# Unrolled group pipeline, with start-up work (weight splitting, second stack fill) moved from the first step into the c-is-None step

A Trainium2 kernel in raw Bass, reviewed for correctness before it was run.

## The reference

~~~python
import numpy as np
import jax
import jax.numpy as jnp
def _softmax(x, axis=-1):
    return jax.nn.softmax(x, axis=axis)
def _gelu(x):
    return jax.nn.gelu(x, approximate=True)
def _silu(x):
    return jax.nn.silu(x)
def _sigmoid(x):
    return jax.nn.sigmoid(x)
def _layernorm(x, axis=-1, eps=1e-05):
    m = jnp.mean(x, axis=axis, keepdims=True)
    v = jnp.var(x, axis=axis, keepdims=True)
    return (x - m) / jnp.sqrt(v + eps)
def _scatter_add(tgt, idx, src, axis=0):
    return tgt.at[idx].add(src)
def _segment_sum(src, seg, n):
    return jax.ops.segment_sum(src, seg, n)
kernel_name = 'mk_xattn_seq_d1_seqx_r8_062081'
def setup_inputs(seed: int=0):
    np.random.seed(seed)
    _w = jnp.asarray
    def _rec_inputs():
        import jax
        import jax.numpy as jnp
        _rk = jax.random.key(seed)
        x = 7.22e-05 + 1 * jax.random.normal(jax.random.fold_in(_rk, 1), (32, 64, 256), jnp.float32)
        _lenS = 64 - jax.random.randint(jax.random.fold_in(_rk, 7), (32,), 0, max(1, 64 // 4) + 1, jnp.int32)
        _lenS2 = 64 - jax.random.randint(jax.random.fold_in(_rk, 8), (32,), 0, max(1, 64 // 4) + 1, jnp.int32)
        _ctx_2048P = jax.random.normal(jax.random.fold_in(_rk, 11), (32, 16, 256), jnp.float32)
        _ctx_2048c = jax.random.dirichlet(jax.random.fold_in(_rk, 511), 0.3 * jnp.ones((16,), jnp.float32), (32, 64))
        _ctx_2048t = jnp.einsum('bsk,bkd->bsd', _ctx_2048c, _ctx_2048P)
        _ctx_2048t = _ctx_2048t * jax.lax.rsqrt(jnp.mean(jnp.square(_ctx_2048t)) + 1e-12) * 0.953939
        ctx_2048 = 2.81802e-05 + 1.00001 * (_ctx_2048t + 0.3 * jax.random.normal(jax.random.fold_in(_rk, 611), (32, 64, 256), jnp.float32))
        _validS = jnp.arange(64)[None, :] < _lenS[:, None]
        _validS2 = jnp.arange(64)[None, :] < _lenS2[:, None]
        _causal = jnp.tril(jnp.ones((64, 64), dtype=bool))
        mask_BxS2_bf1 = jnp.ones((32, 64), dtype=bool)
        return (x, ctx_2048, mask_BxS2_bf1)
    x, ctx_2048, mask_BxS2_bf1 = _rec_inputs()
    def _L0_xattn_setup():
        import jax, jax.numpy as jnp
        import numpy as np
        D = 256
        H = 16
        HD = D // H
        INNER = 4 * D
        EPS = 1e-05
        def layer_norm(x, w, b):
            mu = jnp.mean(x, axis=-1, keepdims=True)
            var = jnp.mean(jnp.square(x - mu), axis=-1, keepdims=True)
            return (x - mu) * jax.lax.rsqrt(var + EPS) * w + b
        key = jax.random.key(seed)
        ks = jax.random.split(key, 12)
        B, LQ, LK = (4, 128, 256)
        std = 0.02
        inp = {'hidden_states': jax.random.normal(ks[0], (B, LQ, D), jnp.float32), 'encoder_hidden_states': jax.random.normal(ks[1], (B, LK, D), jnp.float32), 'encoder_attention_mask': jnp.ones((B, LK), dtype=bool), 'ln1_w': jnp.ones((D,), jnp.float32), 'ln1_b': jnp.zeros((D,), jnp.float32), 'q_w': jax.random.normal(ks[2], (D, D), jnp.float32) * std, 'q_b': jnp.zeros((D,), jnp.float32), 'k_w': jax.random.normal(ks[3], (D, D), jnp.float32) * std, 'k_b': jnp.zeros((D,), jnp.float32), 'v_w': jax.random.normal(ks[4], (D, D), jnp.float32) * std, 'v_b': jnp.zeros((D,), jnp.float32), 'cproj_w': jax.random.normal(ks[5], (D, D), jnp.float32) * std, 'cproj_b': jnp.zeros((D,), jnp.float32), 'ln2_w': jnp.ones((D,), jnp.float32), 'ln2_b': jnp.zeros((D,), jnp.float32), 'fc_w': jax.random.normal(ks[6], (D, INNER), jnp.float32) * std, 'fc_b': jnp.zeros((INNER,), jnp.float32), 'proj_w': jax.random.normal(ks[7], (INNER, D), jnp.float32) * std, 'proj_b': jnp.zeros((D,), jnp.float32)}
        return inp
    _L0_xattn_all = _L0_xattn_setup()
    _L0_xattn_in = {k: v for k, v in _L0_xattn_all.items() if k in ('ln1_w', 'ln1_b', 'q_w', 'q_b', 'k_w', 'k_b', 'v_w', 'v_b', 'cproj_w', 'cproj_b', 'ln2_w', 'ln2_b', 'fc_w', 'fc_b', 'proj_w', 'proj_b')}
    del _L0_xattn_all
    return {'x': x, 'ctx_2048': ctx_2048, 'mask_BxS2_bf1': mask_BxS2_bf1, 'L0_xattn_ln1_w': _L0_xattn_in['ln1_w'], 'L0_xattn_ln1_b': _L0_xattn_in['ln1_b'], 'L0_xattn_q_w': _L0_xattn_in['q_w'], 'L0_xattn_q_b': _L0_xattn_in['q_b'], 'L0_xattn_k_w': _L0_xattn_in['k_w'], 'L0_xattn_k_b': _L0_xattn_in['k_b'], 'L0_xattn_v_w': _L0_xattn_in['v_w'], 'L0_xattn_v_b': _L0_xattn_in['v_b'], 'L0_xattn_cproj_w': _L0_xattn_in['cproj_w'], 'L0_xattn_cproj_b': _L0_xattn_in['cproj_b'], 'L0_xattn_ln2_w': _L0_xattn_in['ln2_w'], 'L0_xattn_ln2_b': _L0_xattn_in['ln2_b'], 'L0_xattn_fc_w': _L0_xattn_in['fc_w'], 'L0_xattn_fc_b': _L0_xattn_in['fc_b'], 'L0_xattn_proj_w': _L0_xattn_in['proj_w'], 'L0_xattn_proj_b': _L0_xattn_in['proj_b']}
def reference(x, ctx_2048, mask_BxS2_bf1, L0_xattn_ln1_w, L0_xattn_ln1_b, L0_xattn_q_w, L0_xattn_q_b, L0_xattn_k_w, L0_xattn_k_b, L0_xattn_v_w, L0_xattn_v_b, L0_xattn_cproj_w, L0_xattn_cproj_b, L0_xattn_ln2_w, L0_xattn_ln2_b, L0_xattn_fc_w, L0_xattn_fc_b, L0_xattn_proj_w, L0_xattn_proj_b):
    import jax
    import jax.numpy as jnp
    def _L0_xattn_ref(hidden_states, encoder_hidden_states, encoder_attention_mask, ln1_w, ln1_b, q_w, q_b, k_w, k_b, v_w, v_b, cproj_w, cproj_b, ln2_w, ln2_b, fc_w, fc_b, proj_w, proj_b):
        import jax, jax.numpy as jnp
        import numpy as np
        D = 256
        H = 16
        HD = D // H
        INNER = 4 * D
        EPS = 1e-05
        def layer_norm(x, w, b):
            mu = jnp.mean(x, axis=-1, keepdims=True)
            var = jnp.mean(jnp.square(x - mu), axis=-1, keepdims=True)
            return (x - mu) * jax.lax.rsqrt(var + EPS) * w + b
        B, LQ, _ = hidden_states.shape
        LK = encoder_hidden_states.shape[1]
        residual = hidden_states
        x = layer_norm(hidden_states, ln1_w, ln1_b)
        q = (x @ q_w + q_b).reshape(B, LQ, H, HD).transpose(0, 2, 1, 3)
        k = (encoder_hidden_states @ k_w + k_b).reshape(B, LK, H, HD).transpose(0, 2, 1, 3)
        v = (encoder_hidden_states @ v_w + v_b).reshape(B, LK, H, HD).transpose(0, 2, 1, 3)
        scale = 1.0 / np.sqrt(HD).astype(np.float32)
        scores = jnp.einsum('bhqd,bhkd->bhqk', q, k) * scale
        mask = encoder_attention_mask[:, None, None, :]
        mask_value = jnp.finfo(scores.dtype).min
        scores = jnp.where(mask, scores, mask_value)
        attn = jax.nn.softmax(scores, axis=-1)
        out = jnp.einsum('bhqk,bhkd->bhqd', attn, v)
        out = out.transpose(0, 2, 1, 3).reshape(B, LQ, D)
        out = out @ cproj_w + cproj_b
        hidden = out + residual
        residual = hidden
        y = layer_norm(hidden, ln2_w, ln2_b)
        y = jax.nn.gelu(y @ fc_w + fc_b, approximate=True)
        y = y @ proj_w + proj_b
        return residual + y
    x = _L0_xattn_ref(x, ctx_2048, mask_BxS2_bf1, L0_xattn_ln1_w, L0_xattn_ln1_b, L0_xattn_q_w, L0_xattn_q_b, L0_xattn_k_w, L0_xattn_k_b, L0_xattn_v_w, L0_xattn_v_b, L0_xattn_cproj_w, L0_xattn_cproj_b, L0_xattn_ln2_w, L0_xattn_ln2_b, L0_xattn_fc_w, L0_xattn_fc_b, L0_xattn_proj_w, L0_xattn_proj_b)
    return x
_drawn_inputs = setup_inputs
def setup_inputs(seed=0):
    import zlib
    import numpy as np
    out = dict(_drawn_inputs(seed))
    spreads = {'L0_xattn_ln1_w': (1.0, 0.6),
     'L0_xattn_ln1_b': (0.0, 0.8),
     'L0_xattn_q_b': (0.0, 0.8),
     'L0_xattn_k_b': (0.0, 0.8),
     'L0_xattn_v_b': (0.0, 0.1),
     'L0_xattn_cproj_b': (0.0, 0.1),
     'L0_xattn_ln2_w': (1.0, 0.6),
     'L0_xattn_ln2_b': (0.0, 0.734),
     'L0_xattn_fc_b': (0.0, 0.1),
     'L0_xattn_proj_b': (0.0, 0.1)}
    factors = {'L0_xattn_q_w': 8.0, 'L0_xattn_k_w': 8.0}
    for name, (base, spread) in spreads.items():
        noise = np.random.default_rng([zlib.crc32(name.encode()), seed]).standard_normal(out[name].shape)
        drawn = base * np.exp(spread * noise) if base else spread * noise
        out[name] = jnp.asarray(drawn.astype(out[name].dtype))
    for name, factor in factors.items():
        out[name] = (out[name] * factor).astype(out[name].dtype)
    return out
~~~

## The kernel before

This version passed the check below.

Parts that the change does not touch are left out, as marked.

~~~python
from contextlib import ExitStack
import numpy as np
import concourse.bass as bass
from concourse import mybir
F32 = mybir.dt.float32
F32R = mybir.dt.float32r
BF16 = mybir.dt.bfloat16
U8 = mybir.dt.uint8
ALU = mybir.AluOpType
ACT = mybir.ActivationFunctionType
AX = mybir.AxisListType
P = 128
B, S, D, H = 32, 64, 256, 16
HD = D // H
INNER = 4 * D
N = B * S
KC = D // P
MB = INNER // P
GT = 256
TT = GT // P
G = N // GT
BG = GT // S
HP = H // 2
EPS = 1e-5
SCALE = 1.0 / float(np.sqrt(np.float32(HD)))
MASKED = -(2.0 ** 100)
PARTS = 3
Q_SLOTS = (0, 0, 0, 1, 1, 2)
K_SLOTS = (0, 1, 2, 0, 1, 0)
MASK_ROW = HD * len(Q_SLOTS)
LOADS_Q = len(Q_SLOTS)
LOADS_K = len(K_SLOTS) + 1
FC_CHUNKS = MB // 2
LOOPED = True
PAIR_OF_ONES = float(np.array([0x3F803F80], np.uint32).view(np.float32)[0])
COLS = {"ln1_w": 0, "ln1_b": 2, "q_b": 4, "k_b": 6, "v_b": 8, "ln2_w": 10, "ln2_b": 12, "fc_b": 14}
N_COLS = 14 + MB
def head_pos(h):
    return (h % 8) * 2 + h // 8
class Group:
    def __init__(self, j, c):
        self.j, self.c = j, c
        self.slot = c % 2
    def count(self, per_group, k=0):
        const = per_group * self.c + k
        if isinstance(self.j, int):
            return 2 * per_group * self.j + const
        return self.j * (2 * per_group) + const
    def loads(self, per_load, before=0):
        const = per_load * (self.c // 2 + 1 - before)
        if isinstance(self.j, int):
            return per_load * self.j + const
# ... lines 53 to 55 left out
def wait(eng, sem, value):
    if isinstance(value, int) and value <= 0:
        return
    eng.wait_ge(sem, value)
def build(nc, x, ctx_t, mask, cols, cproj_b, proj_b, q_w, k_w, v_w, cproj_w, fc_w, proj_w, out):
# ... lines 61 to 64 left out
    with ExitStack() as stack:
        def sb(name, shape, dt=F32):
            return stack.enter_context(nc.sbuf_tensor(name, shape, dt))
        def psum(name, shape, dt=F32):
            return stack.enter_context(nc.psum_tensor(name, shape, dt))
        def sem(name):
            return stack.enter_context(nc.semaphore(name))
        names = ("q", "k", "v", "c")
        w_raw = {n: sb(f"w_raw_{n}", [P, KC, D]) for n in names}
        w_hi = {n: sb(f"w_hi_{n}", [P, KC, D], F32R) for n in names}
        w_lo = {n: sb(f"w_lo_{n}", [P, KC, D], F32R) for n in names}
# ... lines 76 to 224 left out
        def set_stack(eng, s, stacks, word):
            eng.memset(stacks[s][MASK_ROW:P, :, :].rearrange("p h t -> p (h t)").bitcast(F32), word) \
               .then_inc(stacks_set[s], 1)
        def first_full(c):
            return c.c == 0 and isinstance(c.j, int)
        def mlp_out(t, last):
# ... lines 231 to 246 left out
        def _(sp):
# ... lines 248 to 264 left out
            def first_step(a):
# ... lines 266 to 269 left out
                stack_q(a)
            def step(a, b, c, ahead=True):
                if a is not None:
                    if c is None:
# ... lines 274 to 296 left out
            def load_w(name, dst, w):
                sp.dma_start(dst[:], w.rearrange("(k p) n -> p k n", p=P)).then_inc(w_loaded[name], 16)
            load_ctx(Group(0, 0))
            load_w("k", w_raw["k"], k_w)
            load_x(Group(0, 0))
            load_w("v", w_raw["v"], v_w)
            sp.dma_start(col[:], cols[:, :]).then_inc(col_loaded, 16)
            load_w("q", w_raw["q"], q_w)
            sp.dma_start(mask_u8[:], mask.rearrange("(a n) -> a n", a=1)).then_inc(mask_loaded, 16)
# ... lines 306 to 327 left out
        def _(pool):
# ... lines 329 to 331 left out
            gp.memset(power[:], -0.5)
            pool.wait_ge(idents_zeroed, 2)
            for t in (ident, ident_b):
                gp.affine_select(out=t[:], in_=t[:], compare_op=ALU.not_equal, fill=1.0, base=0,
                                 pattern=[[-1, P]], channel_multiplier=1).then_inc(idents_ready, 1)
            def set_select():
                gp.memset(select[:], 0.0).then_inc(select_set, 1)
                for k in range(PARTS):
                    pool.wait_ge(select_set, 1 + k)
                    gp.affine_select(out=select[:], in_=select[:], compare_op=ALU.not_equal, fill=1.0, base=-H * k,
                                     pattern=[[-2, HP], [-1, 2], [0, S]], channel_multiplier=1) \
                      .then_inc(select_set, 1)
            def rest_of_ctx(a):
                pool.wait_ge(ctx_loaded[a.slot], a.loads(16))
                wait(pool, v_made, a.count(1))
                pool.wait_ge(ctx_high, a.count(1, 1))
                gp.tensor_tensor(ctx_lo[:], ctx_in[a.slot][:], ctx_hi[:].bitcast(F32),
                                 ALU.subtract).then_inc(ctx_split, 1)
            def scale_1(a):
                pool.wait_ge(var1_made, a.count(1, 1))
                wait(pool, z_made, a.count(1))
                gp.tensor_tensor(rs1[:], ve1[:], power[:], ALU.pow).then_inc(rs1_made, 1)
            def x_and_bias(a):
                pool.wait_ge(x_loaded[a.slot], a.loads(16))
                wait(pool, hid_made, a.count(2, -2))
                gp.tensor_tensor(xb[a.slot][:], x_in[a.slot][:],
                                 c_bias[:].unsqueeze(1).broadcast_to([P, TT, D]), ALU.add).then_inc(xb_made, 1)
            def set_stacks(s, before):
                pool.wait_ge(before, 1)
                set_stack(gp, s, k_stack, 0.0)
                set_stack(gp, s, q_stack, PAIR_OF_ONES)
                pool.wait_ge(stacks_set[s], 2)
            def first_step(a):
                set_select()
                pool.wait_ge(idents_ready, 2)
                scale_1(a)
                set_stacks(0, rs1_made)
                gp.memset(v_bd[0][:], 0.0).then_inc(v_zeroed, 1)
                third(a, "k", k_second, k_stacked, 16 * LOADS_K, k_third)
                gp.memset(v_bd[1][:], 0.0).then_inc(v_zeroed, 1)
                third(a, "q", q_second, q_stacked, 16 * LOADS_Q, q_third)
                set_stacks(1, q_third)
            def step(a, b, c):
                if a is not None:
                    rest_of_ctx(a)
                    scale_1(a)
                if c is None:
                    pool.wait_ge(bias_ready, 2)
                    x_and_bias(b)
                if c is not None:
                    if b is not None:
                        row_scale(c, 1)
                    keep_hidden(c, 0)
                    keep_hidden(c, 1)
                if a is not None:
                    third(a, "k", k_second, k_stacked, 16 * LOADS_K, k_third)
                    x_and_bias(a)
                if b is not None and c is not None:
                    rest_of_o(b, 0)
                if a is not None:
                    third(a, "q", q_second, q_stacked, 16 * LOADS_Q, q_third)
                if b is not None:
                    if c is None:
                        rest_of_o(b, 0)
                    rest_of_o(b, 1)
                    row_scale(b, 0)
                if b is not None and a is None:
                    row_scale(b, 1)
            def third(g, n, second, stacked, per_load, made):
                pool.wait_ge(second, g.count(1, 1))
                before = Group(g.j, g.c - 1)
                if not (isinstance(g.j, int) and g.c == 0):
                    wait(pool, stacked[before.slot], before.loads(per_load))
                gp.tensor_tensor(part[n, 2][:], rest[n][:], part[n, 1][:], ALU.subtract).then_inc(made, 1)
            def row_scale(g, p):
                pool.wait_ge(var2_made, g.count(2, p + 1))
                gp.tensor_tensor(rs2[:, p:p + 1], ve2[:, p:p + 1], power[:, 0:1], ALU.pow).then_inc(rs2_made, 1)
            def keep_hidden(g, p):
                pool.wait_ge(hid_made, g.count(2, p + 1))
                if p == 0:
                    wait(pool, y_made, g.count(1, -1))
                gp.tensor_tensor(hb[g.slot][:, p, :], hid[:, p, :], pb_rows[:], ALU.add).then_inc(hb_made, 1)
            def rest_of_o(g, p):
                pool.wait_ge(o_high, g.count(2, p + 1))
                wait(pool, projected, g.count(2, p))
                gp.tensor_tensor(o_lo[:], o[:], o_hi[:].bitcast(F32), ALU.subtract).then_inc(o_split, 1)
            run_steps(pool, first_step, step)
        @block.scalar
        def _(act):
# ... lines 421 to 423 left out
            def lead(g, n, made, bank, bias, stacked, per_load, first):
                act.wait_ge(made, g.count(1, 1))
                before = Group(g.j, g.c - 1)
                if not (isinstance(g.j, int) and g.c == 0):
                    wait(act, stacked[before.slot], before.loads(per_load))
                for m in range(KC):
                    last = sc.activation(part[n, 0][:, m, :], bank[:, m, :], ACT.Identity, bias=bias[:, m:m + 1])
                last.then_inc(first, 1)
            def second(g, n, left, made):
                act.wait_ge(left, g.count(1, 1))
                sc.copy(part[n, 1][:], rest[n][:]).then_inc(made, 1)
            def keep_maxima(g, p):
                act.wait_ge(n_turned, g.count(2, p + 1))
                wait(act, shifted, g.count(4, 2 * p))
                sc.copy(n_t[:], n_t_ps).then_inc(n_kept, 1)
            def exp(g, p):
                wait(act, weighed, g.count(2, p - 1))
                for s in range(2):
                    act.wait_ge(shifted, g.count(4, 2 * p + s + 1))
                    sc.activation(probs[p][:, 4 * s:4 * s + 4, :, :],
                                  scores[:, s, :].rearrange("p (h b q) -> p h b q", h=4, b=2),
                                  ACT.Exp, scale=SCALE).then_inc(exped, 1)
            def o_lead(g, p):
                act.wait_ge(o_made, g.count(2, p + 1))
                wait(act, projected, g.count(2, p))
                sc.copy(o_hi[:], o[:]).then_inc(o_high, 1)
            def chunk(g, m):
                act.wait_ge(fc_made, g.count(4, m + 1))
# ... lines 452 to 454 left out
                last.then_inc(gelued, 1)
            def high(dst, src, count):
                sc.copy(dst[:], src[:]).then_inc(count, 1)
            def high_of_ctx(a):
                act.wait_ge(ctx_loaded[a.slot], a.loads(16))
                wait(act, v_made, a.count(1))
                high(ctx_hi, ctx_in[a.slot], ctx_high)
            def keep_even_v(a, zeroed=False):
                act.wait_ge(v_made, a.count(1, 1))
                if zeroed:
                    act.wait_ge(v_zeroed, 2)
                wait(act, weighed, a.count(2, -2))
                for par in range(2):
                    last = sc.copy(
                        v_bd[a.slot][S * par:S * par + S, :, :, par, :]
                        .rearrange("p (t b) h d -> p t b h d", b=2)[:, :, 0, :, :],
                        bank6[0:S, :, :].rearrange("p t (h w d) -> p t h w d", w=2, d=HD)[:, :, :, par, :])
                last.then_inc(v_even_kept, 1)
            def high_of_z(a):
                act.wait_ge(z_turned, a.count(1, 1))
                wait(act, q_made, a.count(1))
                high(z_hi, bank1, z_high)
            def lead_k(a):
                lead(a, "k", k_made, bank0, col[:, COLS["k_b"]:COLS["k_b"] + KC], k_stacked, 16 * LOADS_K, k_lead)
            def lead_q(a):
                lead(a, "q", q_made, bank1, q_bias, q_stacked, 16 * LOADS_Q, q_lead)
            def first_step(a):
                act.wait_ge(w_loaded["k"], 16)
                high(w_hi["k"], w_raw["k"], w_high)
                high_of_ctx(a)
                act.wait_ge(w_loaded["q"], 16)
                act.wait_ge(col_loaded, 16)
                for k in range(KC):
                    w1 = col[:, COLS["ln1_w"] + k:COLS["ln1_w"] + k + 1]
                    last = sc.activation(w_hi["q"][:, k, :], w_raw["q"][:, k, :], ACT.Copy, scale=w1)
                last.then_inc(w_high, 1)
                act.wait_ge(w_loaded["v"], 16)
                high(w_hi["v"], w_raw["v"], w_high)
                high_of_z(a)
                lead_k(a)
                second(a, "k", k_left, k_second)
                act.wait_ge(bias_ready, 1)
                lead_q(a)
                second(a, "q", q_left, q_second)
                keep_even_v(a, zeroed=True)
                act.wait_ge(w_loaded["c"], 16)
                high(w_hi["c"], w_raw["c"], w_high)
                act.wait_ge(w_loaded["fc"], 16)
                for k in range(KC):
                    w2 = col[:, COLS["ln2_w"] + k:COLS["ln2_w"] + k + 1]
                    sc.activation(fc_hi[:, k, :], fc_raw[:, k, :], ACT.Copy, scale=w2).then_inc(w_high, 1)
                act.wait_ge(idents_ready, 2)
            def step(a, b, c):
                if a is not None:
                    high_of_ctx(a)
                if b is not None:
                    fetch_table(ACT.Exp)
                if c is None:
                    act.wait_ge(w_loaded["proj"], 16)
                    high(proj_hi, proj_raw, w_high)
                    lead_k(a)
                if b is not None:
                    keep_maxima(b, 0)
                if a is not None and c is not None:
                    lead_k(a)
                if b is not None:
                    exp(b, 0)
                if a is not None:
                    high_of_z(a)
                    second(a, "k", k_left, k_second)
                if c is None:
                    lead_q(a)
                if b is not None:
                    keep_maxima(b, 1)
                if c is None:
                    second(a, "q", q_left, q_second)
                if c is not None:
                    act.wait_ge(z2_turned, c.count(1, 1))
                    wait(act, fc_made, c.count(4))
                    high(z2_hi, bank0, z2_high)
                if b is not None:
                    exp(b, 1)
                if c is not None:
                    fetch_table(ACT.Gelu_apprx_tanh)
                if a is not None:
                    keep_even_v(a, zeroed=c is None)
                if a is not None and c is not None:
                    lead_q(a)
                if c is not None:
                    if first_full(c):
                        act.wait_ge(bias_ready, 3)
                    chunk(c, 0)
                if a is not None and c is not None:
                    second(a, "q", q_left, q_second)
                if b is not None:
# ... lines 550 to 559 left out
        def _(dve):
            ve = nc.vector
            def rest_of_w(name, count):
                dve.wait_ge(w_high, count)
                ve.tensor_tensor(w_lo[name][:], w_raw[name][:], w_hi[name][:].bitcast(F32),
                                 ALU.subtract).then_inc(w_split, 1)
            def carry_wait():
                ve.memset(wait_carrier[:], 0.0)
            def maxima(g, p):
                dve.wait_ge(scored, g.count(2, p + 1))
                ve.reduce_max(mx[:], scores[:, :, :].rearrange("p s (h k) -> p (s h) k", k=S),
                              AX.X).then_inc(maxed, 1)
                dve.wait_ge(maxed, g.count(2, p + 1))
                wait(dve, n_turned, g.count(2, p))
                ve.tensor_scalar(n_parts[:, 0, :], mx[:], -1.0, None, ALU.mult).then_inc(n_lead, 1)
                dve.wait_ge(n_lead, g.count(2, p + 1))
                ve.scalar_tensor_tensor(n_rest[:], mx[:], -1.0, n_parts[:, 0, :],
                                        ALU.mult, ALU.subtract).then_inc(n_left, 1)
                dve.wait_ge(n_left, g.count(2, p + 1))
                ve.tensor_copy(n_parts[:, 1, :], n_rest[:]).then_inc(n_second, 1)
                dve.wait_ge(n_second, g.count(2, p + 1))
                ve.tensor_tensor(n_parts[:, 2, :], n_rest[:], n_parts[:, 1, :], ALU.subtract).then_inc(n_split, 1)
            def hidden(g, p):
                bank = (bank1, bank5)[p]
                dve.wait_ge(projected, g.count(2, p + 1))
                dve.wait_ge(xb_made, g.count(1, 1))
                wait(dve, hb_made, g.count(2, p - 1))
                ve.tensor_tensor(hid[:, p, :], bank[:, 0, :], xb[g.slot][:, p, :], ALU.add).then_inc(hid_made, 1)
                dve.wait_ge(hid_made, g.count(2, p + 1))
                ve.bn_stats(st2[:, p, :], hid[:, p, :]).then_inc(st2_made, 1)
# ... lines 590 to 592 left out
                dve.wait_ge(mv2_made, g.count(2, p + 1))
                ve.tensor_scalar(ve2[:, p:p + 1], mv2[:, p, 1:2], EPS, None, ALU.add).then_inc(var2_made, 1)
            def normal2(g, p):
                dve.wait_ge(rs2_made, g.count(2, p + 1))
                wait(dve, z2_turned, g.count(1))
                ve.tensor_scalar(z2[:, p, :], hid[:, p, :], mv2[:, p, 0:1], rs2[:, p:p + 1],
                                 ALU.subtract, ALU.mult).then_inc(z2_made, 1)
            def left(g, n, lead, bank, bias, second, rest_made):
                dve.wait_ge(lead, g.count(1, 1))
# ... lines 602 to 606 left out
            def outputs(g, p):
# ... lines 608 to 610 left out
                wait(dve, o_split, g.count(2, p))
                ve.tensor_tensor(o[:], bank7[:, 0, :, :], recip[:], ALU.mult).then_inc(o_made, 1)
            def parts_of(g, m):
                dve.wait_ge(gelued, g.count(4, m + 1))
# ... lines 615 to 617 left out
                ve.tensor_tensor(g_lo[:, 2 * m:2 * m + 2, :], gelu[:, 2 * m:2 * m + 2, :],
                                 g_hi[:, 2 * m:2 * m + 2, :].bitcast(F32), ALU.subtract).then_inc(g_split, 1)
            def stats1(a):
                dve.wait_ge(x_loaded[a.slot], a.loads(16))
# ... lines 622 to 624 left out
            def variance1(a):
# ... lines 626 to 630 left out
                dve.wait_ge(mv1_made, a.count(1, 1))
                ve.tensor_scalar(ve1[:], mv1[:, :, 1], EPS, None, ALU.add).then_inc(var1_made, 1)
            def normal1(a):
                dve.wait_ge(rs1_made, a.count(1, 1))
                wait(dve, z_turned, a.count(1))
                for t in range(TT):
# ... lines 637 to 652 left out
            def rest_of_z(a):
                dve.wait_ge(z_high, a.count(1, 1))
                wait(dve, q_made, a.count(1))
                ve.tensor_tensor(z_lo[:], bank1[:], z_hi[:].bitcast(F32), ALU.subtract).then_inc(z_split, 1)
            def first_step(a):
                rest_of_w("k", 1)
                dve.wait_ge(ctx_high, 1)
                ve.tensor_tensor(ctx_lo[:], ctx_in[0][:], ctx_hi[:].bitcast(F32), ALU.subtract).then_inc(ctx_split, 1)
                stats1(a)
                variance1(a)
                dve.wait_ge(col_loaded, 16)
                ve.tensor_copy(vb_rep[:], col[:, COLS["v_b"]:COLS["v_b"] + KC].unsqueeze(2)
                               .broadcast_to([P, KC, P])).then_inc(vb_repeated, 1)
                ve.memset(ones_bd[:], 0.0).then_inc(ones_zeroed, 1)
# ... lines 667 to 669 left out
                normal1(a)
                dve.wait_ge(w_high, 2)
                for k in range(KC):
                    w1 = col[:, COLS["ln1_w"] + k:COLS["ln1_w"] + k + 1]
                    last = ve.scalar_tensor_tensor(w_lo["q"][:, k, :], w_raw["q"][:, k, :], w1,
                                                   w_hi["q"][:, k, :].bitcast(F32), ALU.mult, ALU.subtract)
                last.then_inc(w_split, 1)
                dve.wait_ge(mask_loaded, 16)
                ve.tensor_scalar(mask_row[:], mask_u8[:], 1.0, -MASKED, ALU.subtract,
                                 ALU.mult).then_inc(mask_ready, 1)
                rest_of_z(a)
                left_k(a)
                rest_of_w("v", 3)
                dve.wait_ge(bias_summed, 1)
                ve.tensor_tensor(q_bias[:], bank7[:, 0, 0, 0:KC], col[:, COLS["q_b"]:COLS["q_b"] + KC],
                                 ALU.add).then_inc(bias_ready, 1)
                left_q(a)
                dve.wait_ge(v_zeroed, 2)
                keep_odd_v(a)
                dve.wait_ge(bias_summed, 2)
                dve.wait_ge(rows_loaded, 32)
                ve.tensor_tensor(c_bias[:], bank5[:, 0, :], cb_rows[:], ALU.add).then_inc(bias_ready, 1)
                rest_of_w("c", 4)
                for k in range(KC):
                    w2 = col[:, COLS["ln2_w"] + k:COLS["ln2_w"] + k + 1]
                    dve.wait_ge(w_high, 5 + k)
                    ve.scalar_tensor_tensor(fc_lo[:, k, :], fc_raw[:, k, :], w2, fc_hi[:, k, :].bitcast(F32),
                                            ALU.mult, ALU.subtract).then_inc(w_split, 1)
            def step(a, b, c):
                if a is not None:
                    stats1(a)
                if c is None or first_full(c):
                    maxima(b, 0)
                if a is not None:
                    variance1(a)
                if c is not None and b is not None:
                    hidden(c, 1)
                if a is not None:
                    normal1(a)
                if c is not None and b is not None:
                    normal2(c, 1)
                if a is not None:
                    left_k(a)
                    rest_of_z(a)
                if b is not None:
                    maxima(b, 1)
                if c is None:
                    left_q(a)
                if b is not None:
                    outputs(b, 0)
                if c is not None:
                    dve.wait_ge(z2_high, c.count(1, 1))
                    wait(dve, fc_made, c.count(4))
                    ve.tensor_tensor(z2_lo[:], bank0[:], z2_hi[:].bitcast(F32), ALU.subtract).then_inc(z2_split, 1)
                if a is not None:
                    keep_odd_v(a)
                if c is None:
                    dve.wait_ge(w_high, 7)
                    ve.tensor_tensor(proj_lo[:], proj_raw[:], proj_hi[:].bitcast(F32),
                                     ALU.subtract).then_inc(w_split, 1)
                elif a is not None:
                    left_q(a)
                if c is not None:
                    parts_of(c, 0)
                    parts_of(c, 1)
                if b is not None:
                    outputs(b, 1)
                if c is not None:
                    parts_of(c, 2)
                    parts_of(c, 3)
                if b is not None:
                    hidden(b, 0)
                    normal2(b, 0)
                if b is not None and a is None:
                    hidden(b, 1)
                    normal2(b, 1)
                if a is not None and c is not None:
                    maxima(a, 0)
                if c is not None and b is not None:
                    dve.wait_ge(mlp_made, c.count(1, 1))
                    dve.wait_ge(hb_made, c.count(2, 2))
                    wait(dve, stored[c.slot], c.loads(16, before=1))
                    ve.tensor_tensor(y[c.slot][:], bank6[:], hb[c.slot][:], ALU.add).then_inc(y_made, 1)
                if b is None:
                    dve.wait_ge(stored[c.slot], c.loads(16, before=1))
                    for t in range(TT):
                        dve.wait_ge(mlp_made, c.count(1, 1 + t))
                        dve.wait_ge(hb_made, c.count(2, 1 + t))
                        ve.tensor_tensor(y[c.slot][:, t, :], mlp_out(t, last=True), hb[c.slot][:, t, :],
                                         ALU.add).then_inc(y_made, 1)
                if c is None:
                    dve.wait_ge(bias_summed, 3)
                    ve.tensor_tensor(fc_bias[:], bank5[:, 1, 0:MB], col[:, COLS["fc_b"]:COLS["fc_b"] + MB],
                                     ALU.add).then_inc(bias_ready, 1)
            run_steps(dve, first_step, step)
        @block.tensor
        def _(pe):
            mm = nc.tensor.matmul
            def three_pass(out_ap, a_hi, a_lo, b_hi, b_lo, first, last):
                mm(out_ap, a_hi, b_hi, start=first, stop=False, skip_group_check=True)
                mm(out_ap, a_lo, b_hi, start=False, stop=False, skip_group_check=True)
                return mm(out_ap, a_hi, b_lo, start=False, stop=last, skip_group_check=True)
            def by_feature(bank, name, r_hi, r_lo):
                for m in range(KC):
                    cols_m = slice(P * m, P * m + P)
                    for k in range(KC):
                        last = three_pass(bank[:, m, :], w_hi[name][:, k, cols_m], w_lo[name][:, k, cols_m],
                                          r_hi[:, k, :], r_lo[:, k, :], m == 0 and k == 0, k == KC - 1)
                return last
            def turn(bank, src):
                for t in range(TT):
                    for k in range(KC):
                        last = nc.tensor.transpose(bank[:, k, P * t:P * t + P], src[:, t, P * k:P * k + P], ident[:])
                return last
            def score(g, p):
                wait(pe, exped, g.count(4, 2 * p))
                q, k = q_stack[g.slot], k_stack[g.slot]
                for h in range(H):
                    for b in range(2):
                        rows = slice(S * (2 * p + b), S * (2 * p + b) + S)
                        last = mm(scores[S * b:S * b + S, h // 8, S * (h % 8):S * (h % 8) + S],
                                  q[:, head_pos(h), rows], k[:, head_pos(h), rows], start=True, stop=True,
                                  skip_group_check=True)
                last.then_inc(scored, 1)
            def turn_maxima(g, p):
                pe.wait_ge(n_split, g.count(2, p + 1))
                mm(n_t_ps, n_parts[:].rearrange("p k h -> p (k h)"), ident_b[:], start=True, stop=True,
                   skip_group_check=True).then_inc(n_turned, 1)
            def shift(g, p):
                q, k = q_stack[g.slot], k_stack[g.slot]
# ... lines 800 to 851 left out
            def make_v(a, t):
# ... lines 853 to 855 left out
                for k in range(KC):
                    last = three_pass(bank6[:, t, :], ctx_hi[:, k, rows], ctx_lo[:, k, rows],
                                      w_hi["v"][:, k, :], w_lo["v"][:, k, :], t == 0 and k == 0, k == KC - 1)
                if t == TT - 1:
                    last.then_inc(v_made, 1)
# ... lines 861 to 864 left out
            def make_q(a):
                pe.wait_ge(z_split, a.count(1, 1))
                by_feature(bank1, "q", z_hi, z_lo).then_inc(q_made, 1)
            def column_sums(out_cols, w_name_raw, vec, blocks):
                for m in blocks:
                    for k in range(KC):
                        last = mm(out_cols[:, m:m + 1], w_name_raw[:, k, P * m:P * m + P],
                                  col[:, COLS[vec] + k:COLS[vec] + k + 1],
                                  start=(m == 0 and k == 0), stop=(k == KC - 1), skip_group_check=True)
                return last
            def first_step(a):
                pe.wait_ge(w_split, 1)
                make_k(a)
                pe.wait_ge(idents_ready, 2)
                turn_z(a)
                pe.wait_ge(col_loaded, 16)
                pe.wait_ge(w_loaded["q"], 16)
                column_sums(bank7[:, 0, 0, 0:KC], w_raw["q"], "ln1_b", range(KC)).then_inc(bias_summed, 1)
                pe.wait_ge(w_split, 2)
                make_q(a)
                pe.wait_ge(w_split, 3)
                make_v(a, 0)
                make_v(a, 1)
                pe.wait_ge(w_loaded["c"], 16)
                pe.wait_ge(vb_repeated, 1)
                for k in range(KC):
                    last = mm(bank5[:, 0, :], vb_rep[:, k, :], w_raw["c"][:, k, :], start=(k == 0),
                              stop=(k == KC - 1), skip_group_check=True)
                last.then_inc(bias_summed, 1)
                pe.wait_ge(w_loaded["fc"], 16)
                pe.wait_ge(bias_ready, 2)
                column_sums(bank5[:, 1, 0:MB], fc_raw, "ln2_b", range(MB // 2))
            def first_score(g):
                pe.wait_ge(k_stacked[g.slot], g.loads(16 * LOADS_K))
                pe.wait_ge(q_stacked[g.slot], g.loads(16 * LOADS_Q))
                score(g, 0)
            def mlp(g, m, t, last_group=False):
                rows = slice(P * t, P * t + P)
                for k in (2 * m, 2 * m + 1):
                    last = three_pass(mlp_out(t, last_group), g_hi[:, k, rows], g_lo[:, k, rows],
                                      proj_hi[:, k, :], proj_lo[:, k, :],
                                      k == 0 and (t == 0 or last_group), k == MB - 1)
                return last
            def step(a, b, c):
                early = c is None or first_full(c)
                if early:
                    pe.wait_ge(v_even_kept, a.count(1))
                    pe.wait_ge(v_odd_kept, a.count(1))
                if c is not None and b is not None:
                    if first_full(c):
                        pe.wait_ge(bias_ready, 3)
                    project(c, 1, a)
                if a is not None:
                    make_k(a)
                if early:
                    if c is None:
                        pe.wait_ge(stacks_set[0], 2)
                    first_score(b)
                if a is not None:
                    if early:
                        make_v(a, 0)
                if b is not None:
                    turn_maxima(b, 0)
                if a is not None:
                    make_v(a, 1 if early else 0)
                if b is not None:
                    if c is None:
# ... lines 932 to 942 left out
                if c is None:
                    make_q(a)
                if a is not None and not early:
                    make_v(a, 1)
                if b is not None:
# ... lines 948 to 953 left out
                if b is not None:
                    shift(b, 1)
                if a is not None and c is not None:
                    make_q(a)
                if c is not None:
                    pe.wait_ge(z2_split, c.count(1, 1))
                    if first_full(c):
                        pe.wait_ge(w_split, 7)
                    fc_chunk(c, 0)
                    pe.wait_ge(hid_made, c.count(2, 2))
                    fc_chunk(c, 1)
                if b is not None:
                    weigh(b, 1)
                if c is not None:
                    for m in (2, 3):
                        pe.wait_ge(gelued, c.count(4, m - 1))
                        fc_chunk(c, m)
                if b is not None:
                    if c is None:
                        pe.wait_ge(w_split, 4)
                    project(b, 0, a)
                if c is None:
                    column_sums(bank5[:, 1, 0:MB], fc_raw, "ln2_b", range(MB // 2, MB)).then_inc(bias_summed, 1)
                elif b is not None:
                    if a is not None:
                        pe.wait_ge(v_even_kept, a.count(1, 1))
                        pe.wait_ge(v_odd_kept, a.count(1, 1))
                    else:
                        pe.wait_ge(y_made, c.count(1))
                    for m in range(FC_CHUNKS):
                        if m == FC_CHUNKS - 1:
                            if a is not None:
                                first_score(a)
                            else:
                                pe.wait_ge(gelued, c.count(4, 4))
                                project(b, 1, a)
                        pe.wait_ge(g_split, c.count(4, m + 1))
                        for t in range(TT):
                            last = mlp(c, m, t)
                    last.then_inc(mlp_made, 1)
                else:
                    pe.wait_ge(y_made, c.count(1))
                    for t in range(TT):
                        for m in range(FC_CHUNKS):
                            pe.wait_ge(g_split, c.count(4, m + 1))
                            last = mlp(c, m, t, last_group=True)
                        last.then_inc(mlp_made, 1)
            run_steps(pe, first_step, step)
_INS = ("x", "ctx_t", "mask", "cols", "cproj_b", "proj_b", "q_w", "k_w", "v_w", "cproj_w", "fc_w", "proj_w")
def kernel(**inputs):
# ... lines 1004 to 1023 left out
    args = [nc.dram_tensor(f"in_{n}", a.shape, mybir.dt.from_np(a.dtype), kind="ExternalInput").ap()
            for n, a in arrays.items()]
    out = nc.dram_tensor("out", (N, D), F32, kind="ExternalOutput").ap()
# ... lines 1027 to 1030 left out
~~~

## The change

The eight groups are emitted unrolled instead of through a hardware loop, and the pipeline start is rebalanced. Splitting the cproj and fc weights and filling the constant rows of stack slot 1 leave the critical first step and run in the second, where `c is None`. All fc column sums are made in one go at the end of PE's first step. Group 1 is now scored at the end of the second step, so the first full step has the same shape as every later one and `early` covers only the start.

~~~diff
--- before.py
+++ after.py
@@ -30,9 +30,9 @@
 MASK_ROW = HD * len(Q_SLOTS)
 LOADS_Q = len(Q_SLOTS)
 LOADS_K = len(K_SLOTS) + 1
 FC_CHUNKS = MB // 2
-LOOPED = True
+LOOPED = False
 PAIR_OF_ONES = float(np.array([0x3F803F80], np.uint32).view(np.float32)[0])
 COLS = {"ln1_w": 0, "ln1_b": 2, "q_b": 4, "k_b": 6, "v_b": 8, "ln2_w": 10, "ln2_b": 12, "fc_b": 14}
 N_COLS = 14 + MB
 def head_pos(h):
@@ -356,9 +356,9 @@
                 wait(pool, hid_made, a.count(2, -2))
                 gp.tensor_tensor(xb[a.slot][:], x_in[a.slot][:],
                                  c_bias[:].unsqueeze(1).broadcast_to([P, TT, D]), ALU.add).then_inc(xb_made, 1)
             def set_stacks(s, before):
-                pool.wait_ge(before, 1)
+                pool.wait_ge(before, 1 + s)
                 set_stack(gp, s, k_stack, 0.0)
                 set_stack(gp, s, q_stack, PAIR_OF_ONES)
                 pool.wait_ge(stacks_set[s], 2)
             def first_step(a):
@@ -369,14 +369,14 @@
                 gp.memset(v_bd[0][:], 0.0).then_inc(v_zeroed, 1)
                 third(a, "k", k_second, k_stacked, 16 * LOADS_K, k_third)
                 gp.memset(v_bd[1][:], 0.0).then_inc(v_zeroed, 1)
                 third(a, "q", q_second, q_stacked, 16 * LOADS_Q, q_third)
-                set_stacks(1, q_third)
             def step(a, b, c):
                 if a is not None:
                     rest_of_ctx(a)
                     scale_1(a)
                 if c is None:
+                    set_stacks(1, rs1_made)
                     pool.wait_ge(bias_ready, 2)
                     x_and_bias(b)
                 if c is not None:
                     if b is not None:
@@ -496,24 +496,24 @@
                 act.wait_ge(bias_ready, 1)
                 lead_q(a)
                 second(a, "q", q_left, q_second)
                 keep_even_v(a, zeroed=True)
-                act.wait_ge(w_loaded["c"], 16)
-                high(w_hi["c"], w_raw["c"], w_high)
-                act.wait_ge(w_loaded["fc"], 16)
-                for k in range(KC):
-                    w2 = col[:, COLS["ln2_w"] + k:COLS["ln2_w"] + k + 1]
-                    sc.activation(fc_hi[:, k, :], fc_raw[:, k, :], ACT.Copy, scale=w2).then_inc(w_high, 1)
                 act.wait_ge(idents_ready, 2)
             def step(a, b, c):
                 if a is not None:
                     high_of_ctx(a)
                 if b is not None:
                     fetch_table(ACT.Exp)
                 if c is None:
+                    act.wait_ge(w_loaded["c"], 16)
+                    high(w_hi["c"], w_raw["c"], w_high)
+                    act.wait_ge(w_loaded["fc"], 16)
+                    for k in range(KC):
+                        w2 = col[:, COLS["ln2_w"] + k:COLS["ln2_w"] + k + 1]
+                        sc.activation(fc_hi[:, k, :], fc_raw[:, k, :], ACT.Copy, scale=w2).then_inc(w_high, 1)
+                    lead_k(a)
                     act.wait_ge(w_loaded["proj"], 16)
                     high(proj_hi, proj_raw, w_high)
-                    lead_k(a)
                 if b is not None:
                     keep_maxima(b, 0)
                 if a is not None and c is not None:
                     lead_k(a)
@@ -688,21 +688,24 @@
                 keep_odd_v(a)
                 dve.wait_ge(bias_summed, 2)
                 dve.wait_ge(rows_loaded, 32)
                 ve.tensor_tensor(c_bias[:], bank5[:, 0, :], cb_rows[:], ALU.add).then_inc(bias_ready, 1)
-                rest_of_w("c", 4)
-                for k in range(KC):
-                    w2 = col[:, COLS["ln2_w"] + k:COLS["ln2_w"] + k + 1]
-                    dve.wait_ge(w_high, 5 + k)
-                    ve.scalar_tensor_tensor(fc_lo[:, k, :], fc_raw[:, k, :], w2, fc_hi[:, k, :].bitcast(F32),
-                                            ALU.mult, ALU.subtract).then_inc(w_split, 1)
             def step(a, b, c):
                 if a is not None:
                     stats1(a)
-                if c is None or first_full(c):
+                if a is not None:
+                    variance1(a)
+                if c is None:
+                    rest_of_w("c", 4)
+                    for k in range(KC):
+                        w2 = col[:, COLS["ln2_w"] + k:COLS["ln2_w"] + k + 1]
+                        dve.wait_ge(w_high, 5 + k)
+                        ve.scalar_tensor_tensor(fc_lo[:, k, :], fc_raw[:, k, :], w2, fc_hi[:, k, :].bitcast(F32),
+                                                ALU.mult, ALU.subtract).then_inc(w_split, 1)
+                    dve.wait_ge(bias_summed, 3)
+                    ve.tensor_tensor(fc_bias[:], bank5[:, 1, 0:MB], col[:, COLS["fc_b"]:COLS["fc_b"] + MB],
+                                     ALU.add).then_inc(bias_ready, 1)
                     maxima(b, 0)
-                if a is not None:
-                    variance1(a)
                 if c is not None and b is not None:
                     hidden(c, 1)
                 if a is not None:
                     normal1(a)
@@ -742,9 +745,9 @@
                     normal2(b, 0)
                 if b is not None and a is None:
                     hidden(b, 1)
                     normal2(b, 1)
-                if a is not None and c is not None:
+                if a is not None:
                     maxima(a, 0)
                 if c is not None and b is not None:
                     dve.wait_ge(mlp_made, c.count(1, 1))
                     dve.wait_ge(hb_made, c.count(2, 2))
@@ -756,12 +759,8 @@
                         dve.wait_ge(mlp_made, c.count(1, 1 + t))
                         dve.wait_ge(hb_made, c.count(2, 1 + t))
                         ve.tensor_tensor(y[c.slot][:, t, :], mlp_out(t, last=True), hb[c.slot][:, t, :],
                                          ALU.add).then_inc(y_made, 1)
-                if c is None:
-                    dve.wait_ge(bias_summed, 3)
-                    ve.tensor_tensor(fc_bias[:], bank5[:, 1, 0:MB], col[:, COLS["fc_b"]:COLS["fc_b"] + MB],
-                                     ALU.add).then_inc(bias_ready, 1)
             run_steps(dve, first_step, step)
         @block.tensor
         def _(pe):
             mm = nc.tensor.matmul
@@ -892,9 +891,9 @@
                               stop=(k == KC - 1), skip_group_check=True)
                 last.then_inc(bias_summed, 1)
                 pe.wait_ge(w_loaded["fc"], 16)
                 pe.wait_ge(bias_ready, 2)
-                column_sums(bank5[:, 1, 0:MB], fc_raw, "ln2_b", range(MB // 2))
+                column_sums(bank5[:, 1, 0:MB], fc_raw, "ln2_b", range(MB)).then_inc(bias_summed, 1)
             def first_score(g):
                 pe.wait_ge(k_stacked[g.slot], g.loads(16 * LOADS_K))
                 pe.wait_ge(q_stacked[g.slot], g.loads(16 * LOADS_Q))
                 score(g, 0)
@@ -905,9 +904,9 @@
                                       proj_hi[:, k, :], proj_lo[:, k, :],
                                       k == 0 and (t == 0 or last_group), k == MB - 1)
                 return last
             def step(a, b, c):
-                early = c is None or first_full(c)
+                early = c is None
                 if early:
                     pe.wait_ge(v_even_kept, a.count(1))
                     pe.wait_ge(v_odd_kept, a.count(1))
                 if c is not None and b is not None:
@@ -972,9 +971,9 @@
                     if c is None:
                         pe.wait_ge(w_split, 4)
                     project(b, 0, a)
                 if c is None:
-                    column_sums(bank5[:, 1, 0:MB], fc_raw, "ln2_b", range(MB // 2, MB)).then_inc(bias_summed, 1)
+                    first_score(a)
                 elif b is not None:
                     if a is not None:
                         pe.wait_ge(v_even_kept, a.count(1, 1))
                         pe.wait_ge(v_odd_kept, a.count(1, 1))
~~~

## The check

The check is the build for the chip, then a run in the instruction-level simulator with its race detector on. The run must end, and the outputs must be finite and agree with the reference within bounds. The ways it can end:

A. it passes
B. a data race: two accesses to the same memory (SBUF, PSUM or DRAM) that nothing orders, a PSUM bank conflict among them
C. a semaphore race: a wait that different increments can meet, or an increment or clear that is not ordered with a wait and can change what the wait sees
D. deadlock or hang: instructions wait on each other for ever, whether the build finds the cycle, the simulator stops, or the run times out
E. NaN or inf turns up in an output or on the way
F. wrong values: finite, but they differ from the reference by more than the check allows
G. a read of memory that was never written or still holds another tile's data, or an access out of bounds
H. the build refuses the kernel: no space, an operand or instruction that the hardware rules do not allow, or a check of the builder such as low-precision accumulation
I. the chip stops the program with an error

## The review, before the run

Step "c None" has a=1, b=0. The first full step has a=2, b=1, c=0.

**Unrolling.** The version before needed an integer `Group(0,0)` as c in one peeled full step, and no other integer c with `c.c == 0`. In the new code `first_full` guards only monotone waits: `bias_ready` 3 and `w_split` 7. `third` and `lead` skip their reuse wait only when `g.c == 0`, which is group 0 if unrolled groups are numbered `Group(0, i)` or carried as `(j, 3)`, `(j, 4)`. The step driver is not shown.

**Weight counters.** ACT raises `w_high` in the order k, q, v, c, fc0, fc1, proj, giving 1 to 7. DVE waits for 4, 5, 6 and later 7. `w_split` keeps the same order, so PE's waits at 4 and 7 still mean cproj and everything. Safe.

**fc bias and bank5.** PE waits `bias_ready` 2, so `c_bias` has left bank5 before the start matmul clears the bank's written bits. Only m=0, k=0 starts; the other columns overwrite and then add, as the Trainium skill's PSUM page describes. `bias_summed` reaches 3 once. DVE reads after that wait and raises `bias_ready` to 3. PE waits for 3 before `project(0,1)` writes bank5. Safe.

**Scores.** `scored` runs (0,0)=1, (0,1)=2, (1,0)=3. `first_score(1)` waits for `exped` 4, meaning all four exps of group 0. `maxima(1,0)` waits for 3 and has `n_turned` 2. `turn_maxima(1,0)` then waits for `n_split` 3. The first full step no longer repeats score or maxima on either engine. Safe.

**bank6 without the early wait.** This is a doubtful place. V of group 1 is in bank6, and the c-None step never reaches the `v_even_kept` wait before the mlp. `make_v(2,0)` must still follow both readers.
- DVE: `keep_odd_v(1)` precedes `maxima(1,0)` in program order. PE runs `turn_maxima(1,0)`, which waits for `n_split` 3, before `make_v(2,0)`.
- ACT: `keep_even_v(1)` precedes `high_of_ctx(2)`. That raises `ctx_high` to 3, Pool's `rest_of_ctx(2)` waits for it, and `make_k(2)` needs the resulting `ctx_split`.

Both chains close on in-order engines. The kernel already relies on that order wherever only `last` carries the increment.

**Stack slot 1.** This is the place of least trust. `set_stacks(1, rs1_made)` waits for 2, which two `scale_1` calls give. It used to stand before `rest_of_ctx(1)`, so `ctx_split` 2 implied the fill was complete; now it stands after.
- PE's read of `q_stack[1]` is still ordered. Pool waits for `stacks_set[1]` 2 before `third(1,"q")`, whose part is one of the six loads counted in `q_stacked[1]`.
- The mask-row DMA into `k_stack[1]` row 96 needs an SP wait on `stacks_set[1]`. SP's branch for `c is None` is hidden and is the natural home for one.
- If SP does wait there, x and ctx of group 1 must already have been issued, because the fill now follows `rest_of_ctx(1)` and `variance1(1)`. Two input slots make that likely.

**Deadlock.** DVE in the c-None step needs `w_high` 6 and `bias_summed` 3 before `maxima(0,0)`. ACT raises `w_high` after `high_of_ctx(1)`, which needs only `ctx_loaded[1]` 16 and `v_made` 1. PE raises `bias_summed` at the end of its first step. Neither needs later DVE work.

PE's `first_score(1)` needs `left_q(1)`, `third(1,"q")` and `exp(0,1)`. All stand before DVE's final `maxima(1,0)` and do not wait for it. `project(0,0)` needs `outputs(0,0)`, also earlier. No cycle found in the visible code.

**Other.** `variance1(1)` rewrites `ve1` after `normal1(0)` waited for `rs1_made` 1. Copy and Identity after `fetch_table(ACT.Exp)` are filler functions in every table set per the skill's ScalarE page. Shapes, dtypes and arithmetic are unchanged, and no buffer is added.

Chances: A 73, B 11, C 2, D 7, E 1, F 2, G 1, H 2, I 1.

Forecast: A.

## The result

The version passed the check.

## Which parts matter

Each of these was run through the same check:

- the change without its part at lines 34 to 360 (from `LOOPED = True`) of the kernel before: failed with a data race ("RaceCondition: Serialization hazard (Pool instruction with Q7 core 6 writing SBUF partitions 96-111 then Pool instruction with Q7 core 0 writing SBUF partitions 96-111): the earlier instruction is Pool instruction #23 and engine Pool is only synchronized with Pool instructions through #20 when the current instruction issues; two Q7 cores both reading, or both writing, the same 16 SBUF partitions at the same time can corrupt data and hang the Pool engine (seen on trn2 hardware). Make the Pool engine wait for the earlier instruction's completion before it ")
- the change without its part at lines 500 to 515 (from `act.wait_ge(w_loaded["c"], 16)`) of the kernel before: passed the check
- the change without its part at lines 692 to 705 (from `rest_of_w("c", 4)`) of the kernel before: failed with a data race ("RaceCondition: Single-core race (core 0) / READ(mx) without proper synchronization with prior op WRITE(mx) which is DVE instruction #74, but this READ is only synchronized with DVE instructions through #70. / Prior Instruction I-1189 : DVE TensorReduce wait:S[scored]>=3 out=[dt.float32@mx_set:[[16, 128], [1, 16]]] in=[dt.float32@scores_set:[[1024, 128], [64, 16], [1, 64]]] op=AluOpType.max axis=AxisListType.X  update:S[maxed]++1")

## Why

**Slot 1's fill and Pool's own cores.** `set_stacks(1, ...)` now follows `rest_of_ctx(a)` and `scale_1(a)` in the step where `c is None`. Those two write all 128 partitions. `set_stack` writes `stacks[s][MASK_ROW:P, ...]`, and MASK_ROW is 16 × 6 = 96, so its memset starts at partition 96.

The tool names this pair of shapes: "Q7 core 6 writing SBUF partitions 96-111 then Pool instruction with Q7 core 0 writing SBUF partitions 96-111". The Trainium skill's GPSIMD Engine Reference says that consecutive Pool instructions are no barrier between cores.

What orders them is `pool.wait_ge(before, 1 + s)`. With s = 1 and `rs1_made` it waits for 2, which group 1's `scale_1` supplies. At the old value 1, the first step's `scale_1` already satisfies it.

The run without lines 34 to 360 raced there, "only synchronized with Pool instructions through #20" against #23. The spacing fits. If #23 is group 1's `scale_1`, then #22 is `rest_of_ctx`, #21 the q `third`, and #20 the memset of `v_bd[1]`, which ACT and DVE had awaited through `v_zeroed`. The absolute numbers cannot be counted, since lines 329 to 331 are left out.

**One `maxima` per half group.** `if a is not None:` before `maxima(a, 0)` now takes group 1's maxima at the end of the `c is None` step, and the `first_full(c)` call is gone. `maxed` is therefore 3 after `maxima(1,0)`, exactly what `dve.wait_ge(maxed, g.count(2, p + 1))` asks (2·1 + 0 + 1).

The run without lines 692 to 705 brought the `first_full` call back beside the new one. By count, the second call's reduction raises `maxed` to 4, but its wait for 3 is already met. Its `tensor_scalar` then reads `mx` with no order after the write, which is the reported race, and the printed reduction carries `wait:S[scored]>=3`. That variant also makes no `fc_bias`, so `bias_ready` would stop at 2. The race came first, and the outcome behind it is not run.

PE agrees with DVE. `early = c is None` drops the score from the first full step, and `first_score(a)` adds it one step earlier. A mismatch on PE alone is not run.

**Weight splits.** `w_high` rises in the order k, q, v, c, fc0, fc1, proj under either placement. The run without lines 500 to 515 passed, so the ACT move is scheduling only and correctness does not need it.

**fc bias.** One call covers `range(MB)` after `bias_ready` 2, when bank5's first half has been read. `bias_summed` reaches 3 once and DVE waits for 3. PE waits `bias_ready` 3 before `project(c, 1, a)` in the first full step. A slip here is not run.

**bank6.** Without the `early` wait in the first full step, `make_v` for group 2 rests, in the code shown, on indirect chains: `n_split` 3 after `keep_odd_v(1)`, and `ctx_split` after `keep_even_v(1)`. The detector accepted the whole, but no run isolates these chains.

**Not settled.** The first part joins `LOOPED = False` with the new threshold, so no run tells whether the loop could stay. The driver and any SP wait before the mask-row load are left out above. The pass shows that they fit, without showing how.

## On a chip

The Pool overlap that the detector refused is one its message calls "seen on trn2 hardware", so that hazard rests on the tool message. Nothing shown tells whether the unrolled, rebalanced start is faster on a chip, or how close a chip's outputs come to the check's bounds.

## The review in hindsight

The forecast was right. A step that a run bears out is the count under "Scores": `scored` 1, 2, 3 matched to one `maxima` each, ending with "The first full step no longer repeats score or maxima on either engine." The left-out run on the DVE part shows that a repeat on DVE is enough for a race on `mx`.

The `w_high` count also holds, and the run with the ACT part restored passes as that count predicts.

There is one real gap. Under "Stack slot 1" the review says that the wait for 2 is one "which two `scale_1` calls give". That closes whether the wait can be met, but not why 2 is needed. The paragraph then turns to PE, which reads the slot, and to SP, which loads the mask row into it.

It named the right place as least trusted but never checked Pool against itself. The memset starts at partition 96, while the Pool instructions just before it start at 0, and the threshold `1 + s` is the line that keeps their cores apart. Reading `MASK_ROW:P` beside `scale_1(a)` would have shown it.

## What to carry to other kernels

When a Pool instruction moves behind others, compare start partitions: if they differ and the partition ranges of two reads or of two writes overlap, check that Pool waits, directly or through another engine, for the completion of every earlier instruction that overlaps it in this way, with a threshold counted for the new place, or that an explicit drain stands between. When a call moves one step earlier, remove the old call on every engine. A repeated call raises its semaphore past a threshold that is already met, so the wait no longer orders the second write. Moving work without changing the order of a shared counter's increments can leave correctness untouched, as the ACT part here did.
